# A change to a kernel

A Trainium2 kernel in raw Bass. Each change is traced through the code before it is run; then its result is given, and at the end why.

## The kernel

This version passes the check below. Parts that the changes do not touch are left out, as marked.

~~~python
from contextlib import ExitStack
import concourse.bass as bass
from concourse import mybir
F32 = mybir.dt.float32
I32 = mybir.dt.int32
BF16 = mybir.dt.bfloat16
ALU = mybir.AluOpType
ACT = mybir.ActivationFunctionType
AX_X = mybir.AxisListType.X
P = 128
N, D = 6250, 256
HEADS, FH = 8, 32
# ... lines 13 to 20 left out
CONSTS, WEIGHTS, ROUTE = 15, 12, 32
EXPS = (5, 14, 28)
NT = -(-N // P)
NP = NT * P
LAST = N - (NT - 1) * P
ROW = D + HEADS
C = D // P
HW = D + 2 * HEADS
QUAD = 4
BODY = 4 * QUAD
ET = 784
EP = ET * P
STEPS = ET + NT - 1
BODIES = STEPS // BODY
SC = -(-STEPS // P)
SW = SC * P
WHOLE = EDGES // P
NB = NT - 1
# ... lines 39 to 42 left out
PAIRS = NT // 2
FJ = HIDDEN // P
EJ = TOPK * FJ
THIRD = 65
PAD_DST = NP - 1
assert STEPS == BODIES * BODY and NT % 16 == 1 and BODIES >= 2 * PAIRS + 4 and CL % 16 == 0
def gps_layer(nc, x, src, dst, gW, g_as, g_ad, g_bias, wq, bq, wk, bk, wv, bv, wo, bo, Wr, br, W1, b1, W2, b2,
              gamma, beta, out, table, src_pad, dst_pad, asrc_tab, smax_tab, xn_d, xa_d, dst_rows, spread):
    with ExitStack() as ctx:
# ... lines 52 to 58 left out
        acc = sb("acc", [P, NT * ROW])
        accx = acc[:, 0:NT * D].rearrange("p (n f) -> p n f", f=D)
        accv = acc[:].rearrange("p (n f) -> p n f", f=ROW)
        aa = sb("aa", [P, NT * 24])
        aav = aa[:].rearrange("p (n k) -> p n k", k=24)
        mr = sb("mr", [P, NT * 2])
# ... lines 65 to 68 left out
        zeros = sb("zeros", [P, D])
# ... lines 70 to 74 left out
        bk_parts, bsum_parts = (sb(n, [THIRD, D], BF16) for n in ("bk_parts", "bsum_parts"))
        part_ones = sb("part_ones", [THIRD, P], BF16)
# ... lines 77 to 85 left out
        idx = sb("idx", [P, BODY], I32)
# ... lines 87 to 90 left out
        flag = sb("flag", [1, 1], I32)
        WORK = 15760
        work = sb("work", [P, WORK])
# ... lines 94 to 103 left out
        before, stepk, moved = htf[:, 0:WHOLE], htf[:, WHOLE:WHOLE + SW], htf[:, WHOLE + SW:WHOLE + 2 * SW]
        kcol, bcol, tcol, tcol_i = area(SC), area(SC), area(SC), area(SC, ints=True)
        b128 = area(SC)
        bthr, bnum, cnt, key = area(1, NB), area(1, NB), area(1, NB), area(1, NB)
        pad_i = area(2 * (EP - EDGES), 1, True).rearrange("p (k e) -> p k e", k=2)
        rows_i = area(2 * SW, ints=True).rearrange("p (k c e) -> p k c e", k=2, c=SC)
        rows_f = area(2 * SW).rearrange("p (k c e) -> p k c e", k=2, c=SC)
        dlb = area(SW // 2).bitcast(BF16).rearrange("p (c e) -> p c e", c=SC)
# ... lines 112 to 119 left out
        bks, bos, gbs, bsum, rest = (area(D, THIRD) for _ in range(5))
        part = area(D // 2, THIRD).bitcast(BF16)
        sm = area(NT * HEADS).rearrange("p (n k) -> p n k", k=HEADS)
        at[0] = 0
        gath = area(BODY * ROW).rearrange("p (t f) -> p t f", f=ROW)
        oh = [area(QUAD * P).rearrange("p (t d) -> p t d", t=QUAD) for _ in range(4)]
        oht = [area(QUAD * P).rearrange("p (t e) -> p t e", t=QUAD) for _ in range(2)]
        away = [area(QUAD * P).rearrange("p (t d) -> p t d", t=QUAD) for _ in range(2)]
        dlr = area(BODY * P // 2).bitcast(BF16).rearrange("p (t e) -> p t e", t=BODY)
        et, el = area(QUAD * HEADS).rearrange("p (t k) -> p t k", t=QUAD), area(QUAD * HEADS).rearrange("p (t k) -> p t k", t=QUAD)
        eu = [area(QUAD * HEADS).rearrange("p (t k) -> p t k", t=QUAD) for _ in range(2)]
        ev = area(QUAD * HEADS).rearrange("p (t k) -> p t k", t=QUAD)
# ... lines 132 to 155 left out
        const, ld, pads, padded, wts, w_att = (sem(n) for n in ("const", "ld", "pads", "padded", "weights", "w_att"))
        setup_dve, setup_pe, rows_got, watt = (sem(n) for n in ("setup_dve", "setup_pe", "rows_got", "watt"))
# ... lines 158 to 160 left out
        h_made, ht_out, aa_kept, gen_zero = (sem(n) for n in ("h_made", "ht_out", "aa_kept", "gen_zero"))
        xn_stored = [sem(f"xn_stored{i}") for i in range(2)]
        stored = [sem(f"table_stored{i}") for i in range(2)]
        rows_turned, srci_made, shift_dve, shift_pe, sm_ready, shift_ready = (sem(n) for n in ("rows_turned", "srci_made", "shift_dve", "shift_pe", "sm_ready", "shift_ready"))
# ... lines 165 to 167 left out
        zeroed, ksum_zero, parts_made = sem("zeroed"), sem("ksum_zero"), sem("parts_made")
        idx_staged, oh_made, oht_made, ad_made, eu_made, eu_pos, p_made, weighed, summed = (
            sem(n) for n in ("idx_staged", "oh_made", "oht_made", "ad_made", "eu_made", "eu_pos", "p_made",
                             "weighed", "summed"))
        added = [sem(f"added{t}") for t in range(QUAD)]
# ... lines 173 to 175 left out
        got = [sem(f"gathered{i}") for i in range(BODY)]
# ... lines 177 to 188 left out
        def field(a, ints=False):
            return (acc[:].bitcast(I32) if ints else acc[:])[0:CH, CL * a:CL * a + CL]
        score = acc[0:CH, 0:CL * HEADS].rearrange("p (j k) -> p j k", k=HEADS)
        f_step, f_dst, i_src, i_dst, i_to = field(8), field(9), field(10, True), field(11, True), field(12, True)
        gx = acc[0:CH, CL * 13:CL * 13 + 16 * HEADS].rearrange("p (j k) -> p j k", k=HEADS)
        gi = acc[:].bitcast(I32)[0:CH, CL * 13 + 128:CL * 13 + 144]
        ends = acc[0:CH, CL * 13 + 144:CL * 13 + 168].rearrange("p (a k) -> p a k", k=HEADS)
        f_next = acc[0:CH, CL * 13 + 168:CL * 13 + 169]
        i_next = acc[:].bitcast(I32)[0:CH, CL * 13 + 169:CL * 13 + 170]
        carry = acc[0:CH, CL * 13 + 176:CL * 13 + 184]
        erow = acc[0:HEADS, CL * 13 + 184:CL * 13 + 184 + 3 * CH].rearrange("p (a c) -> p a c", a=3)
        crow = acc[0:HEADS, CL * 13 + 520:CL * 13 + 520 + 3 * CH].rearrange("p (a c) -> p a c", a=3)
        FAR = 65536.0
        def exact_maxima_pool(pool):
            dst_flat, src_flat = dst_pad.rearrange("t e -> (t e)"), src_pad.rearrange("t e -> (t e)")
            pool.wait_ge(zeroed, 7)
            pool.memset(i_next, PAD_DST + 1).then_inc(gen_pool, 1)
            pool.wait_ge(gen_pool, 1)
            pool.dma_start(i_src, src_flat.rearrange("(p j) -> p j", j=CL)).then_inc(gen_dma, 16)
            pool.dma_start(i_dst, dst_flat.rearrange("(p j) -> p j", j=CL)).then_inc(gen_dma, 16)
            with nc.allow_non_contiguous_dma(reason="one number for each chunk"):
                pool.dma_start(i_next[0:CH - 1, :], dst_flat.rearrange("(p j) -> p j", j=CL)[1:CH, 0:1]).then_inc(gen_dma, 16)
            for t in (asrc_tab, smax_tab):
                pool.dma_start(t.rearrange("(n p) f -> p n f", p=P), aav[:, :, 0:HEADS]).then_inc(gen_dma, 16)
            pool.wait_ge(gen_dma, 80)
            pool.sem_inc(gen_pool, 1)
            with pool.Fori(0, CL // 16) as i:
                pool.tensor_copy(gi, i_src[:, bass.ds(16 * i, 16)]).then_inc(gen_copy, 1)
                pool.wait_ge(gen_copy, 2 * i + 1)
                settle(pool)
                for j in range(16):
                    pool.indirect_dma_start(out=gx[:, j, :], out_offset=None, in_=asrc_tab[:, :],
                                            in_offset=bass.IndirectOffsetOnAxis(ap=gi[:, j:j + 1], axis=0)).then_inc(gen_got, 16)
                pool.wait_ge(gen_got, 256 * i + 256)
                pool.tensor_copy(score[:, bass.ds(16 * i, 16), :], gx).then_inc(gen_copy, 1)
                pool.wait_ge(gen_copy, 2 * i + 2)
                settle(pool)
            pool.sem_inc(gen_pool, 1)
            pool.wait_ge(gen_done, 1)
            with pool.Fori(0, CL // 16) as i:
                pool.tensor_copy(gi, i_to[:, bass.ds(16 * i, 16)]).then_inc(gen_copy2, 1)
                pool.tensor_copy(gx, score[:, bass.ds(16 * i, 16), :]).then_inc(gen_copy2, 1)
                pool.wait_ge(gen_copy2, 2 * i + 2)
                settle(pool)
                for j in range(16):
                    pool.indirect_dma_start(out=smax_tab[:, :], out_offset=bass.IndirectOffsetOnAxis(ap=gi[:, j:j + 1], axis=0),
                                            in_=gx[:, j, :], in_offset=None, bounds_check=NP - 1, oob_is_err=False).then_inc(gen_put, 16)
                pool.wait_ge(gen_put, 256 * i + 256)
                settle(pool)
            pool.dma_start(sm, smax_tab.rearrange("(n p) f -> p n f", p=P)).then_inc(gen_dma, 16)
            pool.wait_ge(gen_dma, 96)
# ... lines 240 to 246 left out
        def exact_maxima_dve(dve, linker):
# ... lines 248 to 257 left out
            then(dve.tensor_copy(ends[:, 1, :], f_dst[:, CL - 1:CL].broadcast_to([CH, HEADS])))
            dve.tensor_copy(ends[:, 2, :], f_dst[:, 0:1].broadcast_to([CH, HEADS]))
# ... lines 260 to 284 left out
        def settle(eng):
            eng.sem_inc(settled, 1)
        def blocks_of(engine, starts, width, k, n):
            return nc.values_load_multi_w_load_instructions(
                starts[0:1, bass.ds(k, n)], engines=[engine], min_val=0, max_val=NB * width,
                skip_runtime_bounds_check_because="a block is the sum of NB comparisons, times width")[1]
        def rows_of(t, i, n=1):
            return t[bass.ds(i * P, n * P), :].rearrange("(n p) f -> p n f", p=P)
        @block.sync
        def _(sp):
            with nc.allow_non_contiguous_dma(reason="the last destination of each edge tile"):
                sp.dma_start(ld_i, dst[0:WHOLE * P].rearrange("(t e) -> e t", e=P)[P - 1:P, :]).then_inc(ld, 16)
            for k in range(2):
                sp.dma_start(accx[:, 8 * k:8 * k + 8, :], rows_of(x, 8 * k, 8)).then_inc(x_in[k], 16)
            for k, (a, b) in enumerate(((src, src_pad), (dst, dst_pad))):
                flat = b.rearrange("t e -> (t e)")
                sp.dma_start(flat[0:EDGES].rearrange("(a b) -> a b", a=32), a.rearrange("(a b) -> a b", a=32)).then_inc(padded, 16)
                if k == 0:
                    sp.wait_ge(pads, 2)
                sp.dma_start(flat[EDGES:EP].rearrange("(a b) -> a b", a=1), pad_i[:, k, :]).then_inc(padded, 16)
            for t, w in ((wg[:, :, 0:D], gW), (wks[:], wk), (wqs[:], wq), (wvs[:], wv), (wos[:], wo), (wrs[:], Wr)):
                sp.dma_start(t, w.rearrange("(c p) f -> p c f", p=P)).then_inc(wts, 16)
            for t, w in ((bvs, bv), (brs, br)):
                sp.dma_start(t[:], w.rearrange("(a f) -> a f", a=1)).then_inc(wts, 16)
            for t, w in ((bks, bk), (bos, bo), (gbs, g_bias)):
                sp.dma_start(t, w.rearrange("(a f) -> a f", a=1).broadcast_to([THIRD, D])).then_inc(wts, 16)
            with nc.allow_non_contiguous_dma(reason="256 numbers"):
                sp.dma_start(bqs[:], bq.rearrange("(c p) -> p c", p=P)).then_inc(wts, 16)
            for k, (t, w) in enumerate(((gam, gamma), (bet, beta))):
                sp.dma_start(t[:], w.rearrange("(a f) -> a f", a=1).broadcast_to([P, D])).then_inc(out_stored[k], 16)
            for k, w in enumerate((g_as, g_ad)):
                sp.dma_start(attb[:, k, :], w.rearrange("(a h) f -> a (h f)", a=1).broadcast_to([P, D])).then_inc(stored[k], 16)
            sp.dma_start(accx[:, 16:NT - 1, :], rows_of(x, 16, NT - 17)).then_inc(x_rest, 16)
            sp.wait_ge(const, CONSTS)
            sp.dma_start(accx[0:LAST, NT - 1, :], x[(NT - 1) * P:N, :]).then_inc(x_rest, 16)
            def store(u, h):
                g = 2 * u + h
                sp.wait_ge(ht_out, 8 * (g + 1) + 2)
                sp.dma_start(rows_of(table, 8 * g, 8), ht[:, 8 * h:8 * h + 8, 0:ROW]).then_inc(stored[h], 16)
                sp.wait_ge(xn_made, 8 * (g + 1))
                sp.wait_ge(xn_stored[h], 16 * u + 16)
                sp.dma_start(rows_of(xn_d, 8 * g, 8), accx[:, bass.ds(8 * g, 8), :]).then_inc(xn_stored[h], 16)
            for h in range(2):
                sp.sem_inc(xn_stored[h], 16)
            with sp.Fori(0, 3) as u:
                for h in range(2):
                    store(u, h)
            sp.wait_ge(ht_out, NT + 2)
            sp.dma_start(table[(NT - 1) * P:NP, :], ht[:, 0, 0:ROW]).then_inc(stored[0], 16)
            sp.wait_ge(xn_made, NT)
            sp.wait_ge(xn_stored[0], 16 * 4)
            sp.dma_start(xn_d[(NT - 1) * P:NP, :], accx[:, NT - 1, :]).then_inc(xn_stored[0], 16)
            sp.wait_ge(xn_stored[0], 16 * 5)
            sp.wait_ge(xn_stored[1], 16 * 4)
            sp.wait_ge(dlb_made, 1)
            sp.dma_start(dst_rows.rearrange("(c p) e -> p c e", p=P), dlb).then_inc(dst_rows_out, 16)
            def kv(r, w=2):
# ... lines 342 to 344 left out
                else:
                    sp.dma_start(xg[:, 0, 0:D], xn_d[(NT - 1) * P:NP, :]).then_inc(xg_in, 16)
            def att(r, w=2):
# ... lines 348 to 350 left out
                else:
                    sp.dma_start(xr[0:LAST, 0, :], x[(NT - 1) * P:N, :]).then_inc(xr_in, 16)
# ... lines 353 to 355 left out
                else:
                    sp.dma_start(xa_d[(NT - 1) * P:NP, :], xo[:, 0, :]).then_inc(xo_stored, 16)
                sp.wait_ge(xo_stored, 16 * (r + 1))
                sp.sem_inc(xo_free, 1)
            with sp.Fori(0, PAIRS) as r:
                kv(r)
            kv(PAIRS, 1)
            with sp.Fori(0, PAIRS) as r:
                att(r)
            att(PAIRS, 1)
            def p2(r, q, w=2):
# ... lines 367 to 369 left out
                else:
                    sp.dma_start(xa[q][:, 0, :], xa_d[(NT - 1) * P:NP, :]).then_inc(xa_in[q], 16)
            with sp.Fori(0, PAIRS // 2) as u:
# ... lines 373 to 376 left out
            sp.wait_ge(y_out, PAIRS + 3)
            for e in range(TOPK):
                pick = bass.ds(sp.value_load(sel_i[0:1, e:e + 1], min_val=0, max_val=EXPERTS - 1), 1)
                sp.dma_start(w1s[:, e, :, :], W1[pick, :, :].rearrange("a (c p) f -> p (a c) f", p=P)).then_inc(w1_in, 16)
                with nc.allow_non_contiguous_dma(reason="512 numbers"):
                    sp.dma_start(b1s[:, e * FJ:(e + 1) * FJ], b1[pick, :].rearrange("a (j p) -> p (a j)", p=P)).then_inc(w1_in, 16)
                sp.dma_start(w2s[:, e * FJ:(e + 1) * FJ, :], W2[pick, :, :].rearrange("a (j p) f -> p (a j) f", p=P)).then_inc(w2_in, 16)
                sp.dma_start(b2s[:, e, :], b2[pick, :].broadcast_to([P, D])).then_inc(w2_in, 16)
            with sp.Fori(0, PAIRS) as u:
                for q in range(2):
                    sp.wait_ge(out_made, 2 * u + q + 1 + 2)
                    sp.dma_start(out[bass.ds((2 * u + q) * P, P), :], ot[q]).then_inc(out_stored[q], 16)
            sp.wait_ge(out_made, NT + 2)
            sp.dma_start(out[(NT - 1) * P:N, :], ot[0][0:LAST, :]).then_inc(out_stored[0], 16)
            sp.wait_ge(out_stored[0], 16 * (PAIRS + 2))
            sp.wait_ge(out_stored[1], 16 * (PAIRS + 1))
        @block.gpsimd
        def _(pool):
            n = [0]
            def link(ins):
                n[0] += 1
                ins.then_inc(const, 1)
                pool.wait_ge(const, n[0])
            pool.memset(pad_i[:, 0, :], 0).then_inc(pads, 1)
            pool.memset(pad_i[:, 1, :], PAD_DST).then_inc(pads, 1)
            link(pool.memset(ones[:], 1.0))
            pool.memset(half[:], -0.5)
            link(pool.memset(zeros[:], 0.0))
            link(pool.memset(ident[:], 0.0))
            link(pool.affine_select(out=ident[:], in_=ident[:], compare_op=ALU.not_equal, fill=1.0, base=0,
                                    pattern=[[-1, P]], channel_multiplier=1))
            link(pool.iota(place[:], [[0, 1]], base=0, channel_multiplier=1, allow_small_or_imprecise_dtypes=True))
            link(pool.iota(bnum, [[0, 1]], base=1, channel_multiplier=1, allow_small_or_imprecise_dtypes=True))
            link(pool.iota(bthr, [[0, 1]], base=P, channel_multiplier=P, allow_small_or_imprecise_dtypes=True))
            link(pool.iota(stepk, [[1, SW]], base=0, channel_multiplier=0, allow_small_or_imprecise_dtypes=True))
            link(pool.iota(kcol, [[P, SC]], base=0, channel_multiplier=1, allow_small_or_imprecise_dtypes=True))
            link(pool.iota(iota_f[:], [[1, P]], base=0, channel_multiplier=0, allow_small_or_imprecise_dtypes=True))
            link(pool.memset(headmask[:], 0.0))
            for k in range(P // FH):
                last = pool.memset(headmask[FH * k:FH * k + FH, FH * k:FH * k + FH], 1.0)
            link(last)
            link(pool.memset(kbmask[:], 0.0))
            for c in range(C):
                for k in range(P // FH):
                    last = pool.memset(kbmask[FH * k:FH * k + FH, c, 4 * c + k:4 * c + k + 1], 1.0)
            link(last)
            link(pool.memset(accx[:, NT - 1, :], 0.0))
            assert n[0] == CONSTS, n[0]
# ... lines 425 to 439 stand in the diff
                    link(pool.tensor_copy(part, left))
                    link(pool.tensor_copy(parts[row:row + 1, :], part[row:row + 1, :]))
# ... lines 442 to 447 stand in the diff
            def zero(u, h):
                pool.wait_ge(xn_stored[h], 16 * u + 32)
                g = 2 * u + h
                pool.memset(accx[:, 8 * g:8 * g + 8, :], 0.0).then_inc(zeroed, 1)
            pool.sem_inc(aa_kept, 16)
            with pool.Fori(0, 2) as u:
                for h in range(2):
                    for j in range(8):
                        keep(16 * u + 8 * h + j, 8 * h + j)
# ... lines 457 to 498 stand in the diff
                t1 = accv[:, bass.ds(2 * r, w), 0:D]
                pool.wait_ge(x1_scaled, r + 1)
                pool.wait_ge(xa_in[q], 16 * u + 16)
                pool.tensor_add(t1, t1, xa[q][:, 0:w, :]).then_inc(x1_made, 1)
            def deviation2(r, q, w=2):
                pool.wait_ge(x1_dve, 3 * r + 3)
                pool.tensor_tensor(mv2[q][:, 0:w, 1], mv2[q][:, 0:w, 1], half[:, 0:w], ALU.pow).then_inc(rstd2_made, 1)
            add_xa(0, 0, 0)
            add_xa(1, 1, 0)
            deviation2(0, 0)
            with pool.Fori(0, PAIRS // 2 - 1) as u:
                for q in range(2):
                    add_xa(2 * u + q + 2, q, u + 1)
                    deviation2(2 * u + q + 1, 1 - q)
            add_xa(PAIRS, 0, PAIRS // 2, 1)
            deviation2(PAIRS - 1, 1)
            deviation2(PAIRS, 0, 1)
            pool.wait_ge(out_stored[0], 16)
            pool.wait_ge(out_stored[1], 16)
            def tail(i, q, u):
                pool.wait_ge(yb_made, i + 1)
                pool.tensor_add(yb[q], yb[q], b2w).then_inc(yb_full, 1)
                pool.wait_ge(z_dve, 3 * i + 3)
                pool.tensor_tensor(mv3[:, 1:2], mv3[:, 1:2], half[:, 0:1], ALU.pow).then_inc(rstd3_made, 1)
                pool.wait_ge(zn_made, i + 1)
                pool.tensor_mul(zt[q], zt[q], gam[:]).then_inc(zg_made, 1)
                pool.wait_ge(zg_made, 2 * i + 1)
                pool.tensor_add(zt[q], zt[q], bet[:]).then_inc(zg_made, 1)
                pool.wait_ge(zg_made, 2 * i + 2)
                pool.wait_ge(out_stored[q], 16 * u + 16)
                pool.tensor_add(ot[q], zt[q], accv[:, bass.ds(i, 1), 0:D].rearrange("p a f -> p (a f)")).then_inc(out_made, 1)
            pool.wait_ge(w2_scaled, 1)
            pool.sem_inc(out_made, 2)
            with pool.Fori(0, PAIRS) as u:
                for q in range(2):
                    tail(2 * u + q, q, u)
            tail(NT - 1, 0, PAIRS)
        @block.scalar
        def _(act):
            act.sem_inc(xts_out, 2)
            act.sem_inc(xts_kept, 2)
            act.sem_inc(ht_out, 2)
            def turn_out(i, q, k):
                act.wait_ge(xs_turned, i + 1 + 2)
                act.wait_ge(h_made, i + 1)
                act.copy(xts[k], bank[q][:, 0:D].rearrange("p (c n) -> p c n", c=C)).then_inc(xts_out, 1)
            def keep_turned(i, q):
                act.copy(xTv[:, :, bass.ds(i * P, P)], bank[q][:, 0:D].rearrange("p (c n) -> p c n", c=C)).then_inc(xts_kept, 1)
            def h_out(i, j, q, u, first):
                act.wait_ge(h_made, i + 1 + 4)
                if first:
                    act.wait_ge(stored[j // 8], 16 * u + 16)
                act.wait_ge(aa_kept, i + 1)
                act.copy(ht[:, j, :], bank[2 + q][:, 0:HW]).then_inc(ht_out, 1)
            def out_of_psum(i, j, u, ahead=2):
                for q in range(ahead):
                    turn_out(i + 2 + q, q, (j + 2 + q) % 4)
                for q in range(ahead):
                    keep_turned(i + 2 + q, q)
                for q in range(2):
                    h_out(i + q, j + q, q, u, (j + q) % 8 == 0)
            for q in range(2):
                turn_out(q, q, q)
            for q in range(2):
                keep_turned(q, q)
            with act.Fori(0, 2) as u:
                for j in range(0, 16, 2):
                    out_of_psum(16 * u + j, j, u)
# ... lines 567 to 574 stand in the diff
                act.dma_start(dlr[:, QUAD * (j % 4):QUAD * (j % 4) + QUAD, :],
                              dst_rows[bass.ds(QUAD * q, QUAD), :].rearrange("(a t) e -> a t e", a=1).broadcast_to([P, QUAD, P])).then_inc(dlr_in[j % 4], 16)
            def one_hot_far(q):
                act.wait_ge(oh_made, q + 1)
                for t in range(QUAD):
                    last = act.activation(away[1][:, t, :], iota_f[:], ACT.Abs, bias=dl[:, bass.ds(QUAD * q + t, 1)], scale=-1.0)
                last.then_inc(away_made, 1)
            def one_hots(q, j, u):
                act.wait_ge(dlr_in[j % 4], 16 * u + 16)
                act.wait_ge(oht_made, q + 1)
                act.activation(away[0], dlr[:, QUAD * (j % 4):QUAD * (j % 4) + QUAD, :], ACT.Abs, bias=place[:], scale=-1.0).then_inc(dlr_used, 1)
                act.wait_ge(away_made, q + 1)
                act.wait_ge(summed, q + 1)
                act.activation(oh[j % 4], away[1], ACT.Relu, bias=ones[:, 0:1], scale=-1.0).then_inc(oh_made, 1)
                act.wait_ge(dlr_used, q + 1 + 4)
                act.wait_ge(ad_made, q + 1)
                act.activation(oht[j % 2], away[0], ACT.Relu, bias=ones[:, 0:1], scale=-1.0).then_inc(oht_made, 1)
            def p_of(q, j):
                act.wait_ge(eu_made, q + 1)
                act.activation(ev, eu[j % 2], ACT.Relu).then_inc(eu_pos, 1)
                act.wait_ge(eu_pos, q + 1)
                act.activation(gath[:, 4 * (j % 4):4 * (j % 4) + 4, D:ROW], ev, ACT.Exp, scale=-1.0).then_inc(p_made, 1)
            def stage(q, j):
                o = QUAD * (j % 4)
                act.copy(idx[:, o:o + QUAD], srci[:, bass.ds(QUAD * q + BODY, QUAD)]).then_inc(idx_staged, 1)
            def kv_h0(r, w=2):
                n = w * P
                act.wait_ge(k_made, r + 1)
                act.copy(kxs[:, :, 0:n], xTv[:, :, bass.ds(2 * P * r, n)]).then_inc(kx_out, 1)
            def kv_h1(r, w=2):
                act.wait_ge(k_made, r + 2)
                act.wait_ge(phi_made, r + 1)
                act.activation(ea[:, 0:w * D], bank[5][:, 0:w * D], ACT.Exp)
                act.activation(eb[:, 0:w * D], bank[5][:, 0:w * D], ACT.Relu).then_inc(k_out, 1)
            def att_h0(r, w=2):
                n = w * P
                act.wait_ge(q_made, r + 1)
                act.wait_ge(phiq_made, r + 1)
                for m in range(C):
                    sl = slice(m * 2 * P, m * 2 * P + n)
                    act.activation(ea[:, sl], bank[5][:, sl], ACT.Exp, bias=bqs[:, m:m + 1])
                    last = act.activation(eb[:, sl], bank[5][:, sl], ACT.Relu, bias=bqs[:, m:m + 1])
                last.then_inc(q_out, 1)
            def att_h1(r, w=2):
                act.wait_ge(rq_made, r + 1)
                act.wait_ge(rq_spread, r + 1)
                act.copy(rqx[:, 0:w * D].rearrange("p (k f) -> p k f", f=FH),
                         rq[:, 0:w * HEADS].unsqueeze(2).broadcast_to([P, w * HEADS, FH])).then_inc(rqx_made, 1)
            def body(i, early, late, left=2):
# ... lines 624 to 638 left out
            act.sem_inc(dlr_used, 4)
            act.sem_inc(p_made, 2)
            act.sem_inc(oht_made, 1)
            act.sem_inc(oh_made, 1)
            act.sem_inc(k_out, 1)
            act.sem_inc(q_out, 1)
# ... lines 645 to 655 left out
            with act.Fori(1, PAIRS) as i:
# ... lines 657 to 660 left out
            with act.Fori(0, PAIRS) as r:
                body(A + r, {}, {0: lambda: att_h0(r), 2: lambda: att_h1(r)})
            body(A + PAIRS, {}, {0: lambda: att_h0(PAIRS, 1), 2: lambda: att_h1(PAIRS, 1)}, left=1)
            body(BODIES - 1, {}, {}, left=0)
            def y_evac(r, q, w=2):
                act.wait_ge(y_turned, r + 1)
                act.copy(xTv[:, :, bass.ds(2 * P * r, w * P)],
                         bank[q][:].rearrange("p (c n) -> p c n", c=C)[:, :, 0:w * P]).then_inc(y_out, 1)
            def normalize(r, q, w=2):
                act.wait_ge(ab_made, 3 * r + 3 + 3)
                act.wait_ge(y_used, r + 1)
                for t in range(w):
                    x1 = accv[:, bass.ds(2 * r + t, 1), 0:D].rearrange("p a f -> p (a f)")
                    last = act.activation(ys[q][:, t, :], x1, ACT.Identity, bias=ab2[q][:, t, 1:2], scale=ab2[q][:, t, 0:1])
                last.then_inc(y_made, 1)
            act.sem_inc(y_out, 2)
            act.sem_inc(y_made, 2)
            normalize(0, 0)
            with act.Fori(0, PAIRS // 2 - 1) as u:
# ... lines 680 to 687 left out
            for k, sl in enumerate((slice(16, 24), slice(40, 48), slice(90, 91))):
# ... lines 689 to 695 left out
            act.sem_inc(hid_out, 4)
            with act.Fori(0, NT // 4) as g:
                hidden(g)
            hidden(NT // 4, 1)
        @block.tensor
        def _(pe):
            pe.wait_ge(const, CONSTS)
            pe.wait_ge(setup_dve, 1)
# ... lines 704 to 707 left out
            pe.wait_ge(setup_dve, 5)
            for k in range(2):
                pe.matmul(bank[2 + k][0:1, 0:SW // 2], ones[0:NB, 0:1], moved[:, k * SW // 2:(k + 1) * SW // 2], start=True, stop=True)
            for c in range(SC):
                last = pe.matmul(bank[4][:, c:c + 1], moved[:, c * P:c * P + P], ones[0:NB, 0:1], start=True, stop=True)
            last.then_inc(setup_pe, 1)
            pe.sem_inc(xs_turned, 2)
            pe.sem_inc(h_made, 4)
            pe.wait_ge(setup_dve, 8)
# ... lines 717 to 731 left out
            with pe.Fori(0, 2) as u:
# ... lines 733 to 737 left out
            for j in range(0, 16, 2):
                for q in range(2):
                    if 32 + j + q + 2 < NT:
# ... lines 741 to 743 left out
            project(NT - 1, 0, 0)
            pe.wait_ge(setup_dve, 9)
            pe.wait_ge(ht_out, NT + 2)
            for k in (1, 0):
                for c in range(SC):
# ... lines 749 to 751 left out
            pe.wait_ge(shift_dve, 2)
            pe.transpose(bank[4][0:16, 0:P], ext, ident[:]).then_inc(shift_pe, 1)
            pe.wait_ge(shift_dve, 4)
            pe.matmul(bank[4][:, 128:144], ones[0:16, :], exd, start=True, stop=True).then_inc(shift_pe, 1)
            pe.wait_ge(shift_dve, 8)
            general = pe.value_load(flag[0:1, 0:1], min_val=0, max_val=1)
            with pe.If(general):
                exact_maxima_pe(pe)
            pe.wait_ge(shift_ready, 1)
            pe.sem_inc(summed, 4)
            pe.sem_inc(ad_made, 2)
            pe.wait_ge(parts_made, 1)
            pe.matmul(bank[6][:], zeros[:, 0:P], zeros[:].unsqueeze(1).broadcast_to([P, C, D]), start=True, stop=False)
            for t in (k_made, g_made, rq_spread, att_made):
                pe.sem_inc(t, 1)
            def spread_ad(q, j, b):
                pe.wait_ge(oht_made, q + 1 + 1)
                if not (isinstance(q, int) and q < 2):
                    pe.wait_ge(eu_made, q - 1)
                for t in range(QUAD):
                    o = AD_AT + 16 * t
                    last = pe.matmul(bank[2 if j % 2 == 0 else 7][:, o:o + 16], oht[j % 2][:, t, :], aa[:, 8:][:, bass.ds(b[t], 16)], start=True, stop=True)
                last.then_inc(ad_made, 1)
            def sum_up(q, j):
                pe.wait_ge(oh_made, q + 1 + 1)
                pe.wait_ge(weighed, q + 1)
                for t in range(QUAD):
                    pe.wait_ge(added[t], q + 4 if t < QUAD - 1 else q + 5)
                    last = pe.matmul(bank[SUMS[t]][:, 0:ROW], oh[j % 4][:, t, :], gath[:, 4 * (j % 4) + t, :], start=True, stop=True)
                last.then_inc(summed, 1)
            def kv_h0(r, ts, w=2):
# ... lines 783 to 785 left out
                for t in ts:
                    o = bank[5][:, t * D:t * D + D]
                    pe.matmul(o, part_ones[:], bk_parts[:], start=True, stop=False)
# ... lines 789 to 825 left out
            def att_h0(r, w=2):
                n = w * P
                pe.wait_ge(q_out, r + 1)
                if not (isinstance(r, int) and r == 0):
                    pe.wait_ge(xo_made, r)
                for m in range(C):
                    for c in range(C):
                        last = pe.matmul(bank[5][:, m * 2 * P:m * 2 * P + n], wqs[:, c, m * P:m * P + P], xTv[:, c, bass.ds(2 * P * r, n)],
# ... lines 834 to 849 left out
            def att_h3(r, rqs, w=2):
# ... lines 851 to 853 left out
                for t in range(w):
                    o = bank[5][:, t * D:t * D + D]
                    pe.matmul(o, part_ones[:], bsum_parts[:], start=True, stop=False)
# ... lines 857 to 859 left out
            def body(i, hooks, last=False):
                b = blocks_of(mybir.EngineType.PE, brow_aa, 24, BODY * i + 3 * QUAD, QUAD if last else BODY)
                for j in range(4):
                    q = 4 * i + j
                    if not (last and j >= 1):
                        spread_ad(q + 3, j + 3, b[QUAD * j:QUAD * j + QUAD])
# ... lines 866 to 869 left out
            b = blocks_of(mybir.EngineType.PE, brow_aa, 24, 0, 3 * QUAD)
            for q in range(3):
                spread_ad(q, q, b[QUAD * q:QUAD * q + QUAD])
# ... lines 873 to 876 left out
            with pe.Fori(1, PAIRS) as i:
# ... lines 878 to 884 left out
            with pe.Fori(1, PAIRS - 1) as r:
# ... lines 886 to 888 left out
            body(BODIES - 1, {0: lambda: att_h2(PAIRS, 1), 2: lambda: att_h3(PAIRS, PAIRS + 1, 1)}, last=True)
            pe.wait_ge(added[QUAD - 1], STEPS // QUAD + 5)
            pe.matmul(bank[2][0:1, 0:D], zeros[:, 0:1], zeros[:, 0:D], start=True, stop=False)
            pe.sem_inc(y_used, 2)
# ... lines 893 to 903 left out
            with pe.Fori(0, PAIRS // 2) as u:
# ... lines 905 to 920 left out
            def experts(g, w=4):
                n = w * P
                for k in range(EJ):
                    e, j = k // FJ, k % FJ
                    pe.wait_ge(hid_out, EJ * g + k + 1)
                    for c in range(C):
                        last = pe.matmul(bank[k % 4][:, 0:n], w1s[:, e, c, j * P:j * P + P], xTv[:, c, bass.ds(4 * P * g, n)],
# ... lines 928 to 937 left out
            with pe.Fori(0, NT // 4) as g:
                experts(g)
            experts(NT // 4, 1)
        @block.vector
        def _(dve):
# ... lines 943 to 949 left out
            def tile_of(i):
                return accx[:, bass.ds(i, 1), :].rearrange("p a f -> p (a f)")
# ... lines 952 to 970 left out
            then = linker(setup_dve)
# ... lines 972 to 986 left out
            for k in range(2):
                for t, width in ((brow_aa, 24), (brow_acc, ROW)):
                    dve.tensor_scalar(t[0:1, k * SW // 2:(k + 1) * SW // 2], bank[2 + k][0:1, 0:SW // 2], float(width), None, ALU.mult)
            then(dve.tensor_copy(bcol, bank[4][:, 0:SC]))
            dve.tensor_scalar(b128, bcol, float(P), None, ALU.mult)
            then(dve.scalar_tensor_tensor(out=tcol, in0=bcol, scalar=-1.0, in1=kcol, op0=ALU.mult, op1=ALU.add))
            then(dve.tensor_scalar(tcol_i, tcol, float(ET - 1), None, ALU.min))
            dve.wait_ge(wts, 16 * WEIGHTS)
            for k in range(2):
                dve.wait_ge(stored[k], 16)
                last = dve.tensor_mul(prod[:, k, :, :], wg[:, :, 0:D], attb[:, k:k + 1, :].broadcast_to([P, C, D]))
            last.then_inc(watt, 1)
            dve.wait_ge(watt, 1)
            for k in range(2):
                for c in range(C):
                    last = dve.tensor_reduce(wg[:, c, D + HEADS * k:D + HEADS * k + HEADS], prod[:, k, c, :].rearrange("p (h f) -> p h f", f=FH), AX_X, ALU.add)
            last.then_inc(watt, 1)
            dve.wait_ge(x_rest, 32)
            with dve.Fori(0, 2) as u:
                for h in range(2):
                    normalize(2 * u + h, h)
                    statistics(2 * u + 2 + h, h)
            normalize(4, 0)
            statistics(6, 0, 1)
            normalize(5, 1)
            normalize(6, 0, 1)
            dve.wait_ge(rows_got, 16 * 2 * SC)
            dve.tensor_copy(rows_f[:, 0, :, :], rows_i[:, 0, :, :])
            for c in range(SC):
                last = dve.tensor_scalar(rows_f[:, 1, c, :], rows_i[:, 1, c, :], b128[:, c:c + 1], None, ALU.subtract)
            last.then_inc(setup_dve, 1)
            dve.wait_ge(setup_dve, 9)
            dve.tensor_copy(dlb, rows_f[:, 1, :, :]).then_inc(dlb_made, 1)
            for k, t in ((1, dl), (0, srci)):
                dve.wait_ge(rows_turned, 2 - k)
                dve.tensor_copy(t[:, 0:512], bank[2 * k][:])
                last = dve.tensor_copy(t[:, 512:SW], bank[2 * k + 1][:, 0:SW - 512])
            last.then_inc(srci_made, 1)
            then = linker(shift_dve)
            dve.wait_ge(aa_kept, NT + 16)
            by_head = aav[:, :, 0:HEADS].rearrange("p n k -> p k n")
            dve.tensor_reduce(ext[:, 0:8], by_head, AX_X, ALU.max)
            then(dve.tensor_reduce(ext[:, 8:16], by_head, AX_X, ALU.min))
            then(dve.tensor_scalar(ext[:, 8:16], ext[:, 8:16], -1.0, None, ALU.mult))
            dve.wait_ge(shift_pe, 1)
            then(dve.tensor_reduce(exr, bank[4][0:16, 0:P], AX_X, ALU.max))
            then(dve.tensor_scalar(exd, ident[0:16, 0:16], exr, None, ALU.mult))
            dve.wait_ge(shift_pe, 2)
            then(dve.tensor_copy(exb, bank[4][:, 128:144]))
            dve.tensor_copy(sm, exb[:, 0:8].unsqueeze(1).broadcast_to([P, NT, HEADS]))
# ... lines 1037 to 1043 stand in the diff
            dve.wait_ge(sm_ready, 1)
            with dve.If(general):
                dve.memset(acc[:], 0.0).then_inc(gen_zero, 1)
# ... lines 1047 to 1052 stand in the diff
                dve.sem_inc(added[t], 4 if t < QUAD - 1 else 5)
            dve.sem_inc(et_made, 2)
            dve.sem_inc(el_made, 2)
            dve.sem_inc(ksum_added, 2)
            for t in (phi_made, phiq_made, qn_made, xo_made, xo_free):
                dve.sem_inc(t, 1)
            def weigh(q, j):
                dve.wait_ge(p_made, q + 1 + 2)
                g = gath[:, 4 * (j % 4):4 * (j % 4) + 4, :]
                h = g[:, :, 0:D].rearrange("p t (k f) -> p t k f", f=FH)
                dve.tensor_mul(h, h, g[:, :, D:ROW].unsqueeze(3).broadcast_to([P, QUAD, HEADS, FH])).then_inc(weighed, 1)
            def score_and_add(score_q, js, u, add_q, b):
                def add(t):
                    if add_q is not None:
                        sums = acc[:, bass.ds(b[t], ROW)]
                        if t == 0:
                            dve.wait_ge(summed, add_q + 1 + 4)
                        dve.wait_ge(added[t - 1], add_q + 5)
                        dve.tensor_add(sums, sums, bank[SUMS[t]][:, 0:ROW]).then_inc(added[t], 1)
                if score_q is None:
                    for t in range(QUAD):
                        add(t)
                    return
                for t in range(QUAD):
                    dve.wait_ge(got[4 * (js % 4) + t], 16 * u + 16)
                dve.wait_ge(ad_made, score_q + 1 + 2)
                ad = bank[2 if js % 2 == 0 else 7][:, AD_AT:AD_AT + 16 * QUAD].rearrange("p (t k) -> p t k", t=QUAD)
                dve.tensor_add(et, gath[:, 4 * (js % 4):4 * (js % 4) + 4, D:ROW], ad[:, :, 0:8]).then_inc(et_made, 1)
                add(0)
                dve.wait_ge(et_made, score_q + 1 + 2)
                dve.scalar_tensor_tensor(out=el, in0=et, scalar=SLOPE, in1=et, op0=ALU.mult, op1=ALU.max).then_inc(el_made, 1)
                add(1)
                dve.wait_ge(el_made, score_q + 1 + 2)
                dve.tensor_sub(eu[js % 2], ad[:, :, 8:16], el).then_inc(eu_made, 1)
                add(2)
                add(3)
            def halves(t, n):
                return t[:, 0:2 * D].rearrange("p (m n) -> p m n", m=2)[:, :, 0:n]
            def kv_h1(r, w=2):
                dve.wait_ge(k_out, r + 2)
                dve.wait_ge(g_made, r + 1)
                dve.scalar_tensor_tensor(out=ph[:, 0:w * D], in0=ea[:, 0:w * D], scalar=1.0, in1=eb[:, 0:w * D],
                                         op0=ALU.min, op1=ALU.add).then_inc(phi_made, 1)
            def kv_h2(r):
                dve.wait_ge(g_made, r + 2)
                dve.wait_ge(ksum_added, r + 2)
                dve.tensor_add(ksum, ksum, bank[5][:, 0:C]).then_inc(ksum_added, 1)
            def m_stage():
                then = linker(m_dve)
# ... lines 1102 to 1110 left out
                then(dve.tensor_mul(kvm, bank[5][:, 0:D].rearrange("p (m f) -> p m f", m=C), headmask[:].unsqueeze(1).broadcast_to([P, C, P])))
# ... lines 1112 to 1134 left out
            def body(i, hooks, last=False):
                b = blocks_of(mybir.EngineType.DVE, brow_acc, ROW, BODY * i, BODY)
                for j in range(4):
                    q = 4 * i + j
                    more = not (last and j >= 2)
                    score_and_add(q + 2 if more else None, j + 2, i + (j + 2) // 4, q, b[QUAD * j:QUAD * j + QUAD])
# ... lines 1141 to 1148 left out
            with dve.Fori(1, PAIRS) as i:
# ... lines 1150 to 1162 left out
            with dve.Fori(1, PAIRS) as r:
                body(A + r, att(r))
            body(A + PAIRS, att(PAIRS, 1))
            body(BODIES - 1, {1: lambda: att_h3(PAIRS, 1), 3: lambda: att_h4(PAIRS, 1)}, last=True)
            dve.wait_ge(added[QUAD - 1], STEPS // QUAD + 5)
            then = linker(den_done)
            den = accv[:, :, D:ROW]
            then(dve.tensor_scalar(den, den, 1e-30, None, ALU.max))
            then(dve.reciprocal(den, den))
            def scale(r, w=2):
                t1 = accv[:, bass.ds(2 * r, w), :]
                h = t1[:, :, 0:D].rearrange("p t (k f) -> p t k f", f=FH)
                dve.tensor_mul(h, h, t1[:, :, D:ROW].unsqueeze(3).broadcast_to([P, w, HEADS, FH])).then_inc(x1_scaled, 1)
            def statistics2(r, q, w=2):
# ... lines 1177 to 1179 left out
                for t in range(w):
                    last = dve.bn_stats(st2[:, t, :], accv[:, bass.ds(2 * r + t, 1), 0:D].rearrange("p a f -> p (a f)"))
                then(last)
                if not (isinstance(r, int) and r == 0):
# ... lines 1184 to 1189 left out
            def factors(r, q, w=2):
                dve.wait_ge(rstd2_made, r + 1)
                dve.wait_ge(y_made, r + 1)
                dve.tensor_copy(mrv[:, bass.ds(2 * r, w), :], mv2[q][:, 0:w, :]).then_inc(ab_made, 1)
# ... lines 1194 to 1196 left out
            dve.sem_inc(ab_made, 3)
# ... lines 1198 to 1200 left out
            with dve.Fori(0, PAIRS // 2 - 1) as u:
# ... lines 1202 to 1254 left out
            dve.sem_inc(z_made, 2)
            def finish(i, q):
                x1 = accv[:, bass.ds(i, 1), 0:D].rearrange("p a f -> p (a f)")
                dve.tensor_scalar(yb[q], x1, mr[:, bass.ds(2 * i, 1)], mr[:, bass.ds(2 * i + 1, 1)], ALU.subtract, ALU.mult).then_inc(yb_made, 1)
# ... lines 1259 to 1271 left out
            with dve.Fori(0, PAIRS) as u:
                for q in range(2):
                    finish(2 * u + q, q)
            finish(NT - 1, 0)
# ... lines 1276 to 1278 left out
_SCRATCH = [("table", (NP, ROW), F32), ("src_pad", (ET, P), I32), ("dst_pad", (ET, P), I32), ("asrc_tab", (NP, HEADS), F32),
# ... lines 1280 to 1297 left out
~~~

## The check

Each version is built for the chip and then run in the instruction-level simulator with its race detector on. The run must end, and the outputs must be finite and agree with the reference within bounds. A version can fail by a data race, a semaphore race, a deadlock, NaN or inf, wrong values, a read of memory that it has not written, or a refusal by the build. The simulator fills memory that was never written with NaN and refuses most reads of bytes that still belong to an earlier tile.

## Change 1, to the kernel above

~~~diff
--- before.py
+++ after.py
@@ -425,15 +425,6 @@
             def deviation(g, h, width=8):
                 pool.wait_ge(stat, 3 * g + 3)
                 pool.tensor_tensor(rstd[h][:, 0:width], mv[h][:, 0:width, 1], half[:, 0:width], ALU.pow).then_inc(rstd_made, 1)
-            for k, t in enumerate((dst_pad, src_pad)):
-                deviation(k, k)
-                if k == 0:
-                    pool.wait_ge(setup_dve, 8)
-                    pool.wait_ge(padded, 64)
-                for c in range(SC):
-                    pool.indirect_dma_start(out=rows_i[:, 1 - k, c, :], out_offset=None, in_=t[:, :],
-                                            in_offset=bass.IndirectOffsetOnAxis(ap=tcol_i[:, c:c + 1], axis=0)).then_inc(rows_got, 16)
-            pool.wait_ge(wts, 16 * WEIGHTS)
             def in_parts(b, parts):
                 left = b
                 for row in (0, 32, 64):
@@ -442,6 +433,22 @@
                     if row < 64:
                         link(pool.tensor_sub(rest, left, part))
                         left = rest
+            deviation(0, 0)
+            pool.memset(part_ones[:], 1.0)
+            pool.memset(bk_parts[:], 0.0)
+            link(pool.memset(bsum_parts[:], 0.0))
+            pool.wait_ge(wts, 16 * WEIGHTS)
+            in_parts(bks, bk_parts)
+            for k, t in enumerate((dst_pad, src_pad)):
+                if k == 1:
+                    deviation(1, 1)
+                else:
+                    pool.wait_ge(setup_dve, 8)
+                    pool.wait_ge(padded, 64)
+                for c in range(SC):
+                    pool.indirect_dma_start(out=rows_i[:, 1 - k, c, :], out_offset=None, in_=t[:, :],
+                                            in_offset=bass.IndirectOffsetOnAxis(ap=tcol_i[:, c:c + 1], axis=0)).then_inc(rows_got, 16)
+            pool.wait_ge(wts, 16 * WEIGHTS)
             def keep(i, j):
                 pool.wait_ge(ht_out, i + 1 + 2)
                 pool.tensor_copy(aav[:, bass.ds(i, 1), 0:16], ht[:, j:j + 1, D:HW]).then_inc(aa_kept, 1)
@@ -457,42 +464,38 @@
                     deviation(2 * u + 2 + h, h)
             pool.wait_ge(rows_got, 16 * 2 * SC)
             link(pool.tensor_add(bsum, bos, gbs))
-            pool.memset(part_ones[:], 1.0)
-            pool.memset(bk_parts[:], 0.0)
-            link(pool.memset(bsum_parts[:], 0.0))
-            in_parts(bks, bk_parts)
+            in_parts(bsum, bsum_parts)
+            pool.sem_inc(parts_made, 1)
             for j in range(8):
                 keep(32 + j, j)
             deviation(6, 0, 1)
-            in_parts(bsum, bsum_parts)
-            pool.sem_inc(parts_made, 1)
             zero(0, 0)
             zero(0, 1)
+            zero(1, 0)
             for j in range(8):
                 keep(40 + j, 8 + j)
-            zero(1, 0)
-            zero(1, 1)
-            zero(2, 0)
             keep(NT - 1, 0)
-            zero(2, 1)
-            pool.wait_ge(xn_stored[0], 16 * 5)
-            pool.memset(acc[:, (NT - 1) * D:], 0.0).then_inc(zeroed, 1)
-            pool.wait_ge(shift_dve, 8)
-            general = pool.value_load(flag[0:1, 0:1], min_val=0, max_val=1)
-            with pool.If(general):
-                exact_maxima_pool(pool)
-            pool.sem_inc(sm_ready, 1)
             pool.wait_ge(stored[0], 16 * 5)
             pool.wait_ge(stored[1], 16 * 4)
             def gathers(i):
                 for j in range(BODY):
                     if j % QUAD == 0:
                         pool.wait_ge(idx_staged, 4 * i + j // QUAD + 1)
-                        pool.wait_ge(summed, 4 * i + j // QUAD + 1)
+                        if not isinstance(i, int):
+                            pool.wait_ge(summed, 4 * i + j // QUAD + 1)
                         settle(pool)
                     pool.indirect_dma_start(out=gath[:, j, :], out_offset=None, in_=table[:, :],
                                             in_offset=bass.IndirectOffsetOnAxis(ap=idx[:, j:j + 1], axis=0)).then_inc(got[j], 16)
-            with pool.Fori(0, BODIES) as i:
+            pool.wait_ge(aa_kept, NT + 16)
+            gathers(0)
+            pool.wait_ge(shift_dve, 8)
+            general = pool.value_load(flag[0:1, 0:1], min_val=0, max_val=1)
+            with pool.If(general):
+                for j in range(BODY):
+                    pool.wait_ge(got[j], 16)
+                exact_maxima_pool(pool)
+            pool.sem_inc(sm_ready, 1)
+            with pool.Fori(1, BODIES) as i:
                 gathers(i)
             pool.sem_inc(x1_made, 2)
             def add_xa(r, q, u, w=2):
@@ -567,8 +570,14 @@
             for j in range(0, 16, 2):
                 out_of_psum(32 + j, j, 2, min(2, NT - 34 - j))
             h_out(NT - 1, 0, 0, 3, True)
+            for g in range(3, 6):
+                act.wait_ge(xn_stored[g % 2], 16 * (g // 2) + 32)
+                act.copy(accx[:, 8 * g:8 * g + 8, :], zeros[:].unsqueeze(1).broadcast_to([P, 8, D])).then_inc(zeroed, 1)
             act.wait_ge(srci_made, 1)
             act.copy(idx[:], srci[:, 0:BODY]).then_inc(idx_staged, 4)
+            act.wait_ge(xn_stored[0], 16 * 5)
+            act.copy(acc[:, (NT - 1) * D:].rearrange("p (a f) -> p a f", a=3),
+                     zeros[:, 0:(NT * ROW - (NT - 1) * D) // 3].unsqueeze(1).broadcast_to([P, 3, (NT * ROW - (NT - 1) * D) // 3])).then_inc(zeroed, 1)
             act.wait_ge(shift_ready, 1)
             def load_dlr(q, j):
                 act.wait_ge(dlr_used, q + 1)
@@ -1037,7 +1046,6 @@
             then(dve.tensor_add(exm, exb[:, 0:8], exb[:, 8:16]))
             then(dve.tensor_reduce(ext[:, 0:1], exm, AX_X, ALU.max))
             then(dve.tensor_scalar(flag[0:1, 0:1], ext[0:1, 0:1], spread, None, ALU.is_gt))
-            dve.wait_ge(zeroed, 7)
             general = dve.value_load(flag[0:1, 0:1], min_val=0, max_val=1)
             with dve.If(general):
                 exact_maxima_dve(dve, linker)
@@ -1047,6 +1055,7 @@
                 dve.wait_ge(gen_zero, 1)
             then(dve.tensor_add(sm, sm, aav[:, :, 8:16]))
             dve.scalar_tensor_tensor(out=aav[:, :, 16:24], in0=sm, scalar=SLOPE, in1=sm, op0=ALU.mult, op1=ALU.max).then_inc(shift_ready, 1)
+            dve.wait_ge(zeroed, 7)
             dve.memset(ksum, 0.0).then_inc(ksum_zero, 1)
             dve.wait_ge(ksum_zero, 1)
             for t in range(QUAD):
~~~

### Trace

1. Hunks in order.
 - Hunk 1 (pool): the block with the `deviation` calls and the `rows_i` gathers moves below `in_parts`.
 - Hunk 2 (pool): `deviation(0, 0)`, three memsets, the `wts` wait and `in_parts(bks, bk_parts)` come first, then the gathers. Touches `part`, `rest`, `bk_parts`, `bsum_parts`, `part_ones`, `const`.
 - Hunk 3 (pool): `in_parts(bsum, bsum_parts)` and `parts_made` move ahead of `keep(32 + j, j)`. Four of seven clears leave pool. `gathers(0)` runs before the `flag` load without a `summed` wait, and the loop becomes `Fori(1, BODIES)`. Touches `gath`, `got`, `aa_kept`, `sm_ready`.
 - Hunk 4 (act): three clears of eight tiles and one clear of the tail of `acc`, all with `then_inc(zeroed, 1)`, reading `zeros`.
 - Hunks 5 and 6 (dve): `dve.wait_ge(zeroed, 7)` moves from before `If(general)` to before `dve.memset(ksum, 0.0)`.

2. Can the early `in_parts(bks, ...)` block pool or read unloaded data? It waits for `wts` at 16 * 12 = 192. SP issues 6 + 2 + 3 + 1 = 12 such DMAs. Before them SP needs only `pads` at 2, which pool raises at its start. No printed SP wait there needs a later pool instruction, so the full count arrives and `bks` has landed. `link` raises `const` past 15, while outside readers ask only for `CONSTS` = 15 or more, and `assert n[0] == CONSTS` stands earlier. Each dependent pair inside `in_parts` has a `link` wait, which answers the Trainium skill's warning (GPSIMD Engine Reference) that consecutive Pool instructions do not synchronise the Q7 cores.

3. Are `part` and `rest` shared with something live at the earlier time? They are taken right after `bks`, `bos` and `gbs` from one moving offset, and those three are filled by SP very early. The reset `at[0] = 0` comes after `sm`. Lines 112 to 119 are left out, but no printed area between `bks` and `sm` folds back. The later overlay users `dlr`, `oh` and `away` are first touched after `shift_ready`, which needs all the keeps, and these follow `in_parts(bsum, ...)` in pool. That order is tighter than before.

4. Do the row gathers still run correctly? For k = 0, pool waits `setup_dve` at 8 and `padded` at 64, then issues 7 gathers. For k = 1, `deviation(1, 1)` comes first, then 7 more. `deviation(0, 0)` still precedes everything. The total is 14 * 16 = 224, matching `16 * 2 * SC`. DVE reaches `setup_dve` 8 before its wait for `wts`, with no pool dependency on the moved work. No cycle is formed.

5. Pool's clears against the keeps. `zero(0, 0)` waits `xn_stored[0]` at 32, `zero(0, 1)` waits `xn_stored[1]` at 32, and `zero(1, 0)` waits `xn_stored[0]` at 48. At that moment 40 keeps are done, so `aa_kept` is 16 + 40 = 56. The ACT wait in `h_out(i)` is `i + 1`, at most 49, so ACT is not held by the delayed keeps 40 to 48. SP's stores of groups 0 to 2 need `ht_out` up to 26 and `xn_made` up to 24. `deviation(6, 0, 1)` comes before the clears. No deadlock arises.

6. ACT's clears. g = 3 waits `xn_stored[1]` at 16 + 32 = 48; g = 4 waits `xn_stored[0]` at 64; g = 5 waits `xn_stored[1]` at 64. SP starts each at 16 and adds 16 per u, so group 2u + h ends at 16u + 32: 48, 64 and 64. These agree. The store of a group also waited for `ht_out` at 8(g+1)+2 and `xn_made` at 8(g+1), so the projection of those tiles and the normalization are finished before the clear. SP issues the next DMA on one of these semaphores only after the earlier full count, so partial increments cannot satisfy a wait early.

7. The tail. `NT * ROW - (NT - 1) * D` = 12936 - 12288 = 648, and 648 / 3 = 216, which fits in `zeros[:, 0:216]`. The output view is [P, 3, 216] and so is the input. The copied range begins exactly at tile 48 of `accx` and ends at the end of `acc`. Its wait, `xn_stored[0]` at 80, is met by the last store: 16 + 48 + 16. The eight-tile form is [P, 8, 256] on both sides. Both operands are fp32 SBUF, which ScalarE may read and write.

8. Is `zeros` visible to ACT, which has no printed `const` wait? The pool memset is linked into `const`; PE waits `const` at `CONSTS` before anything that raises `h_made` through real work, and ACT's `h_out` waits that. A chain of completions therefore precedes the new copies.

9. Count of `zeroed`: three from pool, three plus one from ACT, so 7. Printed waits ask for 7 only, so all increments are needed in any arrival order. ACT raises its last one before `act.wait_ge(shift_ready, 1)`, hence DVE waiting for 7 after raising `shift_ready` cannot form a cycle.

10. Does anything touch `acc` before DVE's moved wait? The first PE sums need `added`, whose initial `sem_inc` follows the wait, and DVE's adds follow it too. Under `If(general)`, pool waits `zeroed` at 7 before writing the fields. The opening of `exact_maxima_dve`, lines 248 to 257, is left out, so whether it writes `acc` before a pool signal cannot be read. The printed part uses `f_dst`, whose source `i_dst` pool loads after its own `zeroed` wait. `dve.memset(acc[:], 0.0)` follows `sm_ready`, thus the wait by pool.

11. Early `gathers(0)`. Old `summed` values 1 to 4 came from `pe.sem_inc(summed, 4)` after `shift_ready`; this protection is gone. What lies under `gath`? It spans 16 * 264 = 4224 columns from offset 0 of `work`. `ht` needs 16 * 272 = 4352 columns, and the first printed names after the hidden allocator are slices of `htf`. If `htf` starts at 0, `gath` lies entirely in it. Its last readers are the table stores (`stored[0]` at 80, `stored[1]` at 64, both waited) and the keeps (`aa_kept` at 16 + 49 = 65, newly waited). The placement itself is in omitted lines 94 to 103.

12. Would other setup areas under `gath` matter? `rows_f` is turned before `srci_made`, which ACT waits before raising `idx_staged` by 4; pool waits 1, 2, 3, 4. `sm` is the last setup area, beyond roughly 4775 columns of listed areas plus 1408 more, even without `htf`. The placement of `ext`, `exd` and `exb` is not printed.

13. Are the first gather's table and indices complete? Both `stored` waits precede it, so every row of `table` has landed. `idx` is copied once `srci_made` is up, and the index wait stands before each group of four.

14. Loop seam. Body 1 starts with `idx_staged` at 5 and `summed` at 5, the latter being 4 plus the first real sum, so `gath` slots 0 to 3 are not overwritten early. Body 51 is the last, and each `got[j]` ends at 52 * 16 as before. In body 0 DVE asks for 16 per `got`. The added waits in `If(general)` ask for the same 16 and come after all sixteen issues. `isinstance(i, int)` is true only for the direct call.

15. Weighing. Counts, values, shapes and engine rules all agree, and no cycle appears. The riskiest new access is the write of `gath` by `gathers(0)` while DVE and PE still compute the shift. It is closed by `pool.wait_ge(aa_kept, NT + 16)` with the two `stored` waits, given `gath` over `ht`. What stays open is the hidden layout of the small shift buffers and the hidden start of `exact_maxima_dve`. The forecast is that the version passes.

Verdict before the run: it passes the check (chance of passing: 82 in 100).

### Result

The version passed the check.

## Why change 1 passed

A near version failed with a data race:

~~~text
RaceCondition: Single-core race (core 0)
WRITE(work) without proper synchronization with prior op READ(work) which is Pool instruction #126, but this WRITE is only synchronized with Pool instructions through #114. The current op is SDMA packets on SWDGE queue 0 (qPoolDynamic) engines 0,1,2,3,4,5,6,7,8,9,10,11,12,13,14,15 (#20 on engine 0).
Prior Instruction I-705 :  PL TensorCopy wait:S[ht_out]>=51 out=[dt.float32@aa_set+1152:[[1176, 128], [1, 16]]] in=[dt.float32@work_set+1818:[[15760, 128], [1, 16]]]  update:S[aa_kept]++1
[cut]
~~~

From that version to this one:

~~~diff
--- before.py
+++ after.py
@@ -487,4 +487,5 @@
                     pool.indirect_dma_start(out=gath[:, j, :], out_offset=None, in_=table[:, :],
                                             in_offset=bass.IndirectOffsetOnAxis(ap=idx[:, j:j + 1], axis=0)).then_inc(got[j], 16)
+            pool.wait_ge(aa_kept, NT + 16)
             gathers(0)
             pool.wait_ge(shift_dve, 8)
~~~

The riskiest move is `gathers(0)`: it now writes `gath` without its `summed` wait, while setup data still sits under `gath` after `at[0] = 0`. The passing version has `pool.wait_ge(aa_kept, NT + 16)` before it.

The near version lacks only that line. Its message names the reader: the TensorCopy with `wait:S[ht_out]>=51` and output at `aa_set+1152`. As 1152 = 48 * 24, it is `keep(NT - 1, 0)`. It reads `work` columns 1818 to 1833, inside `gath` slot 6 (columns 1584 to 1847). The writer is a gather on the Pool DMA queue.

The `stored` waits prove that SDMA finished reading `ht`, not that Pool's own copy did. The copy stands earlier on the same queue, but the message counts Pool as synchronized only through #114, while the copy is #126. `settle` only increments a semaphore. The deciding rule is the message's: issue order does not finish a Pool compute read before a later DMA writes. `aa_kept` at 65 (16 + 49 keeps) does.

In the starting kernel the first `summed` wait covered this: PE raised it after `shift_ready`, and DVE had waited `aa_kept` at `NT + 16`.

On a chip. No chip run of this version is shown, and a pass in the simulator leaves that open.

The trace in hindsight. The forecast was right. Step 11 decided it, naming the keeps as readers and the `aa_kept` wait as their guard. Its layout guess "If `htf` starts at 0, `gath` lies entirely in it" fails: 1818 - 256 puts `ht` at column 1562, so `gath` columns 0 to 1561 lie outside `ht`, and what lies under them is not printed.

Step 3 says "all the keeps, and these follow `in_parts(bsum, ...)`"; keeps 0 to 31 come before it.

Step 12's 4775 assumes a value of `EDGES` that is not printed. Steps 3, 10, 11 and 12 rested on left-out lines. The pass settles, for the simulator only, the doubt about the small shift buffers. It settles the start of `exact_maxima_dve` only if a checked run took the `If(general)` branch, which is not shown.

To carry over. When a Pool-issued gather is moved ahead of a wait and writes reused memory, list every earlier reader and writer of those bytes, Pool's own copies included, and for each find a wait from which its completion follows, directly or through another engine, or an explicit drain.
